# A change to a kernel

A Trainium2 kernel in raw Bass. Each change is traced through the code before it is run; then its result is given, and at the end why.

## The inputs

The reference program's inputs, by name, type and shape:

~~~text
x: float32 [6250, 256]
src: int32 [100000]
dst: int32 [100000]
edge_weight: float32 [100000]
L0_mix_W_qk: float32 [2, 256, 256]
L0_mix_b_qk: float32 [2, 256]
L0_mix_W_v: float32 [256, 256]
L0_mix_b_v: float32 [256]
L0_mix_gamma: float32 [256]
L0_mix_beta: float32 [256]
L0_ffn_gamma: float32 [256]
L0_ffn_beta: float32 [256]
L0_ffn_Wr: float32 [256, 8]
L0_ffn_br: float32 [8]
L0_ffn_W1: float32 [8, 256, 512]
L0_ffn_b1: float32 [8, 512]
L0_ffn_W2: float32 [8, 512, 256]
L0_ffn_b2: float32 [8, 256]
~~~

## The kernel

This version passes the check below. Parts that the changes do not touch are left out, as marked.

~~~python
from contextlib import ExitStack
import concourse.bass as bass
from concourse import mybir
F32 = mybir.dt.float32
BF16 = mybir.dt.bfloat16
I32 = mybir.dt.int32
U32 = mybir.dt.uint32
ALU = mybir.AluOpType
ACT = mybir.ActivationFunctionType
AX_X = mybir.AxisListType.X
P = 128
PI = 3.141592653589793
# ... lines 13 to 16 left out
def gnn_layer(nc, x, src, dst, edge_weight, W_qk, b_qk, W_v, b_v, bn_gamma, bn_beta,
              gamma, beta, Wr, br, W1, b1, W2, b2, out):
    N, D = x.shape
    NE = src.shape[0]
    NX, _, H = W1.shape
    KB = D // P
    NT = (N + P - 1) // P
    FULL = N // P
# ... lines 25 to 34 left out
    G = 3
    HALVES = tuple(tuple(range(h, min(h + 2, G))) for h in range(0, G, 2))
# ... lines 37 to 49 left out
    NGR, HG = NCH // CK, HC // CK
    HK, RK = 16, 10
    HS = HG * HK
    STEPS = HS + (NGR - HG) * RK
    WIDE = 3 * 2
    LEVELS = 6
# ... lines 56 to 63 left out
    TOKEN, MEAN, DEV, GATE = D, D + 1, D + 2, D + 3
    DM = D + 6
    DC = D + 2 * NX + 2
    AVG = D + 2 * NX
    NXF = 4
    QS = FULL // 4 + 1
# ... lines 70 to 73 left out
    with ctx:
# ... lines 75 to 87 left out
        R1 = sb("R1", [P, NT * DM])
# ... lines 89 to 134 left out
        chunk = Carve(R1)
        turned_rows = chunk(KB, G * P)
        assert chunk.at <= early_rows.at
        chunk.at = early_rows.at
# ... lines 139 to 153 left out
        LmI = chunk(G, P)
        Yt = chunk(G, P)
        Wc = chunk(G, P)
        Jt = chunk(G, P)
        chunk.at += (4 - G) * 14 * P
        at_both = chunk.at
        Both = chunk(G, D)
        chunk.at = at_both + 4 * D
        Bmat = chunk(G, D)
        Rt = chunk(G, D, dt=BF16)
        STm = chunk(G, D)
        GT = chunk(G, KB * P)
# ... lines 166 to 171 stand in the diff
        events_h = found_at(HC, BK * HREC)
        assert found_at.at <= 6 * 4 * D
        at_pick = found_at.at
        past_r, mask_r, picked_r = found_at(RB, BK + 1), found_at(RB, BK), found_at(RB, REC, BK)
        assert found_at.at <= at_both
        found_at.at = at_pick
        past_h, mask_h, picked_h = found_at(HC, BK + 1), found_at(HC, BK), found_at(HC, HREC, BK)
        assert found_at.at <= at_both
        found_at.at = at_pick
# ... lines 181 to 183 left out
        found_at.at = at_both
# ... lines 185 to 191 left out
        wk, wv, Pacc, wq, wqT, bn = [soft(KB, D) for _ in range(6)]
        bvB = soft(D)
        addrow = Pacc.rearrange("p k d -> p (k d)")[:, 0:DC]
        addhi = Pacc.rearrange("p k d -> p (k d)")[:, DC:DC + DC // 2].bitcast(BF16)
        turned0 = soft(KB, D)
# ... lines 197 to 208 left out
        before = tabled(CK * P)
# ... lines 210 to 216 left out
        Tc, Tm, Tb = [table(KB, STEPS) for _ in range(3)]
# ... lines 218 to 221 left out
        eqk = flat_Tm[:, 0:2 * HS].rearrange("p (g k) -> p g k", g=2)
        got = flat_Tb[:, 0:4 * HS].rearrange("p (g w k) -> p g w k", g=2, w=2)
        assert table.at <= 11 * D
# ... lines 225 to 231 stand in the diff
        w1c = [moe(KB, H) for _ in range(2)]
        xm = [moe(DM) for _ in range(2)]
        xmT = [moe(D) for _ in range(2)]
        hT = [moe(H // P, P) for _ in range(2)]
        yb = [moe(D) for _ in range(2)]
        rebuilt = [moe(D) for _ in range(2)]
        firsts = [moe(D) for _ in range(2)]
        b2t = [moe(D) for _ in range(2)]
        blend = [moe(D) for _ in range(2)]
        ident = sb("ident", [P, P])
# ... lines 242 to 244 left out
        ones = sb("ones", [P, P])
# ... lines 246 to 260 left out
        slotkey = sb("slotkey", [P, G])
# ... lines 262 to 269 left out
        ab = sb("ab", [P, G, 2])
        abo = sb("abo", [P, G, 2])
        mixab = sb("mixab", [P, 4, G])
        flush = sb("flush", [P, 2, KB])
# ... lines 274 to 276 left out
        Mrot = sb("Mrot", [P, KB, D])
        comb = sb("comb", [P, KB, DC])
        small = sb("small", [P, 16])
        unread = sb("unread", [P, 8])
        bq_c = sb("bq_c", [P, KB])
        bk_c = sb("bk_c", [P, KB])
        bng_c = sb("bng_c", [P, KB])
        bnb_c = sb("bnb_c", [P, KB])
        gam_c = sb("gam_c", [P, KB])
        bet_c = sb("bet_c", [P, KB])
        wr_s = sb("wr_s", [P, KB, NX])
        wrg = sb("wrg", [P, KB, NX])
        add_c = sb("add_c", [P, KB])
        stdv = sb("stdv", [P, NT])
        brB = sb("brB", [P, NX])
        b1c = sb("b1c", [P, NX, H // P])
        addparts = sb("addparts", [96, DC], BF16)
# ... lines 294 to 300 left out
        gsum = sb("gsum", [P, KB, QS])
        rsum = sb("rsum", [P, KB])
        n_groups_i = sb("n_groups_i", [1, 1], I32)
        mvl = sb("mvl", [P, KB, 2])
        lamstats = sb("lamstats", [P, KB, 6])
        csum = sb("csum", [P, KB])
# ... lines 307 to 324 left out
        zrow = sb("zrow", [P, DM])
# ... lines 326 to 342 left out
        bank = [twin_banks[i // 2][:, 512 * (i % 2):512 * (i % 2) + 512] for i in range(8)]
# ... lines 344 to 347 left out
        TB, apV, misc = bank[4], bank[5], bank[7]
        apM = [bank[6][:, 0:D], bank[5][:, D:2 * D]]
        S = {}
# ... lines 351 to 366 left out
            def link(ins):
                n[0] += 1
                ins.then_inc(s, 1)
                eng.wait_ge(s, n[0])
# ... lines 371 to 375 left out
        def settle(eng):
            eng.sem_inc(S["dve_settled"] if eng is nc.vector else S["pool_settled"], 1)
        def parts_of(v):
            return v[0:EVEN], v[EVEN:EP]
        def bcast_row(ap, n):
            return ap.rearrange("(a n) -> a n", a=1).broadcast_to([P, n])
# ... lines 382 to 384 left out
        c_t, c_o, c_cs, c_co, c_last, c_cz = [cur[:, i, :] for i in range(6)]
        RANGED, SUMMED, HEAD_SUMMED, TOTALLED, SPLIT, LOW_A, LOW_B, HIGH, HIST_READ, BLOCKS, PAIRED, PAIRS_READ, HEADED, PICKED, PLACED, GAM_IN, SCANNED, CARRIED, RESCALED, SCALED = range(1, 21)
        HEAD_IN, HEAD_ANGLES, ENDS, HEADS, NUMBERS_OUT, REST_ANGLES = range(1, 7)
# ... lines 388 to 393 stand in the diff
            return HK if g < HG else RK
        def cells_of(g):
            wh, wr = 2 + WIDE * HK, 2 + WIDE * RK
# ... lines 397 to 402 left out
        SPANS = ((0, HG, 0), (HG, 2 * HG, HS), (2 * HG, NGR, HS + HG * RK))
        def cells_view(span):
            g0, g1, _ = span
# ... lines 406 to 436 left out
        NG12 = FULL // 4
# ... lines 438 to 443 left out
        def _(sp):
# ... lines 445 to 449 left out
            def load_half(half):
                sp.dma_start(x_all[:, 4 * half:4 * half + 4, :], xg_src[:, 4 * half:4 * half + 4, :]).then_inc(S["xld0" + "ab"[half]], 16)
# ... lines 452 to 460 left out
            for dstt, s in ((wq, W_qk[0]), (wv, W_v)):
                sp.dma_start(dstt, s.rearrange("(k p) e -> p k e", p=P)).then_inc(S["wload"], 16)
            sp.dma_start(wr_s[:, :, :], Wr.rearrange("(k p) e -> p k e", p=P)).then_inc(S["wload"], 16)
            for dstt, s in ((bq_c, b_qk[0]), (bng_c, bn_gamma), (bnb_c, bn_beta), (gam_c, gamma), (bet_c, beta)):
                with nc.allow_non_contiguous_dma(reason="one column of a small vector"):
                    sp.dma_start(dstt[:, :], s.rearrange("(k p) -> p k", p=P)).then_inc(S["wload"], 16)
            for dstt, s, n in ((bvB, b_v, D), (brB, br, NX)):
                sp.dma_start(dstt[:, :], bcast_row(s, n)).then_inc(S["wload"], 16)
# ... lines 469 to 472 left out
            sp.dma_start(hrec_d[HP * HL:HP * HL + BK, :].rearrange("(o l) r -> o (l r)", o=1), zrow[0:1, 0:BK * HREC]).then_inc(S["hrec_out"], 16)
            sp.wait_ge(S["sines"], 4)
            for into, out_of in zip(parts_of(erec_d[0:NE, :].rearrange("(p l) r -> p (l r)", p=EP)), parts_of(erec.rearrange("p l r -> p (l r)"))):
                sp.dma_start(into, out_of).then_inc(S["erec_out"], 16)
# ... lines 477 to 479 left out
            sp.dma_start(incl_d[NB:NB + 1, :], zrow[0:1, 0:BL]).then_inc(S["incl_out"], 16)
            sp.wait_ge(S["edge_pool"], NUMBERS_OUT)
            with nc.allow_non_contiguous_dma(reason="four words per partition"):
                for into, out_of in zip(parts_of(ends_d), parts_of(inclc.rearrange("p (c l) -> p c l", l=BL)[:, :, BL - 1])):
                    sp.dma_start(into, out_of).then_inc(S["ends_out"], 16)
            sp.wait_ge(S["ends_out"], 32)
            sp.wait_ge(S["xn_ready"], 4)
            sp.dma_start(ends, ends_d.rearrange("a b -> (a b)").rearrange("(o n) -> o n", o=1).broadcast_to([P, NB])).then_inc(S["ends_in"], 16)
            for into, out_of in zip(parts_of(incl_out), parts_of(inclc[:, :])):
                sp.dma_start(into, out_of).then_inc(S["incl_out"], 16)
            sp.wait_ge(S["incl_out"], 48)
            sp.wait_ge(S["mix_acc"], NG12 + 1)
# ... lines 492 to 500 left out
            for c in range(2):
                r = c * HALF + NX * STRIDE
                sp.dma_start(send_d[r:r + P, :], zrow[:, :]).then_inc(S["zeros_out"], 16)
# ... lines 504 to 545 left out
        def _(pool):
# ... lines 547 to 779 left out
            pl = chain(pool, S["addparts_ok"])
# ... lines 781 to 844 left out
        def _(act):
            eps, eps_sq = small[:, 0:1], small[:, 12:13]
# ... lines 847 to 851 left out
            def norm_rows(q, b):
# ... lines 853 to 855 left out
                for t in range(nt):
                    tt = tile_at(q) + t
                    last = nc.scalar.activation(xng[b][0:r, t, :], x_all[0:r, bass.ds(tt, 1), :].rearrange("p a d -> p (a d)"), ACT.Identity,
                                                bias=nmr[0:r, bass.ds(tt, 1)], scale=rstd[0:r, bass.ds(tt, 1)])
                last.then_inc(S["xn_ready"], 1)
            def search():
                act.wait_ge(S["ends_in"], 16)
                for g in range(G):
                    last = nc.scalar.activation(junk[:, g, :], ends, ACT.Sign, bias=sought[:, g:g + 1], scale=-1.0,
                                                accum_out=seen[:, 0, g:g + 1])
                last.then_inc(S["blk_seen"], 1)
            def search_in():
                act.wait_ge(S["rows_in"], 16 * G)
                for g in range(G):
                    last = nc.scalar.activation(rows[:, g, :], rows[:, g, :], ACT.Sign, bias=sought[:, g:g + 1], scale=-1.0,
                                                accum_out=seen[:, 1, g:g + 1])
# ... lines 872 to 889 left out
            def exps(q):
# ... lines 891 to 894 left out
                for kb in range(KB):
                    last = nc.scalar.activation(ex[:, kb, 0:W], bank[2 + kb][:, 0:W], ACT.Exp,
                                                bias=ebias[:, kb:kb + 1], accum_out=gsum[:, kb, q:q + 1])
                last.then_inc(S["exp_done"], 1)
            unread_at = iter(range(8))
            def table_of(func):
                c = next(unread_at)
                nc.scalar.activation(unread[:, c:c + 1], small[:, 0:1], func)
            def edge_numbers():
                act.wait_ge(S["edges"], 96)
                for w, v in ((1, i_raw), (2, j_raw), (3, theta)):
                    nc.scalar.activation(erec[:, :, w], v, ACT.Copy).then_inc(S["sines"], 1)
            def edge_counts():
                act.wait_ge(S["edge_dve"], TOTALLED)
                nc.scalar.activation(erec[:, :, 0], incl, ACT.Identity, bias=sums4[0:EP, 0:1]).then_inc(S["sines"], 1)
            def pair_angles(k):
# ... lines 911 to 914 left out
                nc.scalar.activation(cn, cn, ACT.Sin, bias=small[:, 13:14], scale=-1.0).then_inc(S["angles_done"], 1)
# ... lines 916 to 955 left out
            nc.scalar.activation(h_cos, h_cos, ACT.Sin, bias=small[0:HP, 13:14], scale=-1.0).then_inc(S["sines"], 1)
# ... lines 957 to 982 left out
            nc.scalar.activation(cos_of[:, HC:NCH], cos_of[:, HC:NCH], ACT.Sin, bias=small[:, 13:14], scale=-1.0).then_inc(S["sines"], 1)
            search_in()
            def onehot_rows(c, m):
                if c == 0:
                    act.wait_ge(S["edge_dve"], PLACED)
                    act.wait_ge(S["mix_psum"], NG12 + 1)
                if c >= RING:
                    act.wait_ge(S["T_psum"], c - RING + 1)
# ... lines 991 to 1002 stand in the diff
                act.wait_ge(S["V_psum"], k * G + (g + 1))
                nc.scalar.activation(Vs[:, :], apV[:, 0:D], ACT.Copy).then_inc(S["V_done"], 1)
            def moved_GT(k):
                for h, gs in enumerate(HALVES):
                    act.wait_ge(S["GT_psum"], k * 2 + (h + 1))
                    nc.scalar.activation(GT[:, gs[0]:gs[-1] + 1, :], gb[h][:, 0:len(gs), :], ACT.Copy).then_inc(S["GT_done"], 1)
            def better(k, lv):
                into = Yt if lv < LEVELS - 1 else Jt
# ... lines 1011 to 1013 left out
                for hf, gs in enumerate(HALVES):
                    act.wait_ge(S["o2_psum"], k * NEWT + (2 * lv + hf + 1))
                    nc.scalar.activation(into[0:P - d, gs[0]:gs[-1] + 1, d:P], o2[hf][0:P - d, 0:len(gs), d:P], ACT.Copy).then_inc(S["Y_done"], 1)
            def left_of_L(k):
                act.wait_ge(S["Lready"], k + 1)
                nc.scalar.activation(Lleft[:, :, :], LmI[:, :, 0:P // 2], ACT.Copy).then_inc(S["Lleft_own"], 1)
            def inverse_so_far(k):
                act.wait_ge(S["Y_done"], k * NEWT + (2 * LEVELS))
                nc.scalar.activation(Jt[:, :, :], Yt[:, :, :], ACT.Copy).then_inc(S["Jt_own"], 1)
            def scaled(k, which, gs):
# ... lines 1024 to 1028 left out
                into, ones_, by = ((Bmat, Rt, c_cs), (Both, Ot, c_co))[which]
# ... lines 1030 to 1038 left out
            act.sem_inc(S["Y_done"], 2)
            act.wait_ge(S["empty_group"], 1)
            act.sem_inc(S["ST_ready"], 1)
            with loop(act, 0, n) as k:
# ... lines 1043 to 1049 left out
                scaled(k, 0, HALVES[1])
# ... lines 1051 to 1054 left out
                scaled(k, 1, HALVES[1])
                better(k, 4)
                inverse_so_far(k)
                last_writes(k)
                better(k, 5)
                pair_angles(k + 2)
# ... lines 1061 to 1071 stand in the diff
                dev = row_all[0:r, at:at + nt, DEV]
                for t in range(at, at + nt):
                    last = nc.scalar.activation(squares[0:r, t - at, :], row_all[0:r, t, 0:D], ACT.Square, bias=row_all[0:r, t, MEAN:MEAN + 1], scale=-1.0,
                                                accum_out=row_all[0:r, t, DEV:DEV + 1])
                last.then_inc(S["squared"], 1)
                act.wait_ge(S["squared"], q + 1)
                nc.scalar.activation(dev, dev, ACT.Sqrt, bias=eps_sq[0:r, :], scale=(1.0 + EPS) / D).then_inc(S["std_done"], 1)
            def normed(q, nt=4, r=P):
                act.wait_ge(S["scl_ready"], q + 1)
                for t in range(nt):
                    z = row_all[0:r, first_tile(q) + t, 0:D]
                    last = nc.scalar.activation(z, z, ACT.Identity, bias=shift[0:r, q % 2, t:t + 1], scale=scl[0:r, q % 2, t:t + 1])
# ... lines 1084 to 1090 left out
            for e in range(NX // 2, NX):
                r = act.value_load(ends_i[0:1, e:e + 1], min_val=0, max_val=2 * HALF - P)
                act.dma_start(send_d[bass.ds(r, P), :], zrow[:, :]).then_inc(S["pads1"], 16)
            act.wait_ge(S["wexp_need"], 1)
            nc.scalar.activation(wexp[:, :], topd[:, :], ACT.Exp).then_inc(S["wexp_done"], 1)
            def moe_in(i, b):
                act.wait_ge(S["xmT_psum"], i + 1)
                for kb in range(KB):
                    last = nc.scalar.activation(xmT[b][:, kb * P:(kb + 1) * P], bank[b][:, kb * P:(kb + 1) * P], ACT.Identity,
                                                bias=bet_c[:, kb:kb + 1], scale=gam_c[:, kb:kb + 1])
                last.then_inc(S["xmT_done"], 1)
            def moe_gelu(i, b):
                e = act.value_load(ttab[0:1, 0, bass.ds(i, 1)], min_val=0, max_val=NX - 1)
                at_least(act, S["y_psum"], i)
                for c in range(H // P):
# ... lines 1106 to 1110 left out
                    last = nc.scalar.activation(hT[b][:, c, :], bank[2 + 2 * b + c // 2][:, (c % 2) * P:(c % 2 + 1) * P], ACT.Gelu,
                                                bias=b1c[:, bass.ds(e, 1), c])
# ... lines 1113 to 1121 left out
            act.sem_inc(S["hT_done"], 1)
# ... lines 1123 to 1131 left out
        def _(dve):
# ... lines 1133 to 1136 left out
            own = chain(dve, S["dve_own"])
# ... lines 1138 to 1164 left out
            def maxima(q):
# ... lines 1166 to 1168 left out
                nc.vector.reduce_max(grp_m[:, :], twin_banks[1][:, :].rearrange("p (b n) -> p b n", b=KB)[:, :, 0:W], AX_X).then_inc(S["dve"], 1)
# ... lines 1170 to 1176 left out
                STT(ebias[:, :], bk_c[:, :], 1.0, now[:, :], ALU.mult, ALU.subtract).then_inc(S["ebias_ready"], 1)
# ... lines 1178 to 1399 left out
            def done(k, i, ins):
# ... lines 1401 to 1434 left out
            def find_last(k):
                dve.wait_ge(S["D_psum"], k + 1)
                STT(lastw, misc[:, G * KB:G * KB + G], 0.0, single, ALU.is_equal, ALU.mult).then_inc(S["swap_ready"], 1)
            def first_guess(k):
# ... lines 1439 to 1441 left out
                TT(Yt[:, :, :], TB[:, 0:G * P].rearrange("p (g n) -> p g n", g=G),
                   ident2.rearrange("p (a n) -> p a n", a=1).broadcast_to([P, G, P]), ALU.add).then_inc(S["Y_ready"], 1)
# ... lines 1444 to 1469 left out
            def apply_m(k, g):
                for kb in range(KB):
                    dve.wait_ge(S["M_psum"], k * (2 * G) + (2 * g + kb + 1))
                    last = STT(Mrot[:, kb, :], Mrot[:, kb, :], keep[:, g, kb:kb + 1], apM[kb], ALU.mult, ALU.add)
                last.then_inc(S["M_done"], 1)
            def kept(k):
                dve.wait_ge(S["M_done"], k * G + (G + 1))
# ... lines 1477 to 1479 left out
            def rank_rows(c):
# ... lines 1481 to 1484 left out
                STT(matched[:, g % 2, at:at + n], bank[5 + g % 2][:, 0:n], t_of[:, c:c + 1], before[:, CK * P - n:CK * P], ALU.is_equal, ALU.mult,
                    accum_out=rank[:, c:c + 1]).then_inc(S["rank_own"], 1)
            def onehot_rows(c):
                if c >= RING:
                    dve.wait_ge(S["T_psum"], c - RING + 1)
                TS(onehot[:, c % RING, :], col1b, t_of[:, c:c + 1], None, ALU.is_equal).then_inc(S["onehot_dve"], 1)
            def place_events(c):
# ... lines 1492 to 1495 left out
                STT(placed[:, c % RING_P, 2:2 + WIDE * K].rearrange("p (w k) -> p w k", w=WIDE), over_tiles(col0[:, 0:K], WIDE), rank[:, c:c + 1],
                    parts[:, c, :].rearrange("p (w a) -> p w a", a=1).broadcast_to([P, WIDE, K]), ALU.is_equal, ALU.mult).then_inc(S["placed_ok"], 1)
            def build_composites():
                tl = el
# ... lines 1500 to 1511 left out
                nc.vector.tensor_reduce(bad[:, 5:6], over.rearrange("p b g -> p (b g)"), AX_X, ALU.add).then_inc(S["pair_dve"], 1)
                nc.vector.memset(hist3[:, :, 0, 0], 1.0)
                nc.vector.memset(hist3[:, :, 1, 0], 0.0)
                for g0, g1, s0, s1, K in ((0, HG, 0, HS, HK), (HG, NGR, HS, STEPS, RK)):
                    n = g1 - g0
                    TT(Tm[:, :, s0:s1].rearrange("p b (g k) -> p b g k", k=K),
                       col0[:, 0:K].rearrange("p (b g k) -> p b g k", b=1, g=1).broadcast_to([P, KB, n, K]),
                       cells[:, :, g0:g1].rearrange("p b (g k) -> p b g k", k=1).broadcast_to([P, KB, n, K]), ALU.is_ge)
                TS(Tc, A, 3.0, None, ALU.is_ge)
                tl(STT(Tb, A, 3.0, A, ALU.is_lt, ALU.mult))
                tl(TT(Tm, Tm, Tb, ALU.add))
                TT(hist3[:, :, 2, 0:HS], Tc[:, :, 0:HS], Bv[:, :, 0:HS], ALU.mult)
                tl(STT(Tb, A, 3.0, Bv, ALU.is_lt, ALU.mult))
# ... lines 1525 to 1527 left out
                last.then_inc(S["pair_dve"], 1)
                dve.wait_ge(S["edge_pe"], OVERS)
                tl(nc.vector.tensor_reduce(bad[:, 7:8], bank[6][:, 0:KB], AX_X, ALU.add))
# ... lines 1531 to 1543 stand in the diff
                dve.wait_ge(S["edge_pe"], SWAPPED)
                abo = bank[5][:, 0:2 * G].rearrange("p (g w) -> p g w", w=2)
                TT(mixab[:, 1, :], co, abo[:, :, 1], ALU.mult)
                tl(TT(co, co, abo[:, :, 0], ALU.mult))
                tl(TT(cz, mixab[:, 0, :], mixab[:, 1, :], ALU.add))
                slow = bad[:, 8:9].bitcast(U32)
                tl(nc.vector.copy_predicated(fld[:, 2:5, :].rearrange("p a g -> p (a g)"), slow.broadcast_to([P, 3 * G]), neutral[:, 0:3 * G]))
                nc.vector.tensor_copy(flush[:, 0, :], hist3[:, :, 0, STEPS])
                tl(nc.vector.tensor_copy(flush[:, 1, :], hist3[:, :, 1, STEPS]))
                tl(nc.vector.copy_predicated(flush[:, :, :].rearrange("p a k -> p (a k)"), slow.broadcast_to([P, 2 * KB]), calm[:, :, :].rearrange("p a k -> p (a k)")))
                dve.sem_inc(S["pair_dve"], 1)
            mix_step(NG12 - 2)
# ... lines 1556 to 1561 stand in the diff
            event_rows()
            mix_step(NG12)
            dve.wait_ge(S["exp_done"], NG12 + 1)
            for kb in range(KB):
# ... lines 1566 to 1571 stand in the diff
            TS(before[:, (CK - 1) * P:CK * P], col0[:, 0:P], prow[:, :], None, ALU.is_lt)
            el(TS(col1b, col0[:, :], 1.0, None, ALU.add))
# ... lines 1574 to 1607 left out
            dve.wait_ge(S["mix_acc"], NG12 + 1)
            dve.sem_inc(S["M_done"], 1)
# ... lines 1610 to 1613 left out
            with loop(dve, 0, n) as k:
# ... lines 1615 to 1626 left out
                apply_m(k, 1)
                factor(k, 3)
                mark_latest(k1)
                apply_m(k, 2)
# ... lines 1631 to 1634 left out
                factor(k, 5)
                rows_read(k)
# ... lines 1637 to 1714 stand in the diff
            nc.vector.tensor_copy(comb[:, :, D:D + NX], bank[6][:, 0:KB * NX].rearrange("p (a e) -> p a e", a=KB)).then_inc(S["comb_dve"], 1)
            nc.vector.memset(ohb[:, :, :], 0.0)
            nc.vector.memset(topd[:, :], 0.0)
            xl = own
# ... lines 1719 to 1721 left out
            def sum_rows(q, nt=4, r=P):
# ... lines 1723 to 1734 left out
                dve.sem_inc(S["std_need"], 1)
# ... lines 1736 to 1746 left out
            def choose(q, nt=4, r=P):
# ... lines 1748 to 1761 left out
                dve.sem_inc(S["msk_ready"], 1)
# ... lines 1763 to 1779 left out
            dve.sem_inc(S["wexp_need"], 1)
            place_rows(NG12, *group(NG12))
            tl = own
# ... lines 1783 to 1796 left out
            nc.vector.tensor_reduce(entry[:, :], walk[:, :, :], AX_X, ALU.add).then_inc(S["entry_ready"], 1)
# ... lines 1798 to 1801 left out
            dve.sem_inc(S["tiles_ready"], 1)
            def make_gates():
# ... lines 1804 to 1809 left out
                dve.sem_inc(S["gates_ok"], 1)
# ... lines 1811 to 1889 left out
        def _(pe):
            link = chain(pe, S["pe"])
            mm, tr = nc.tensor.matmul, nc.tensor.transpose
# ... lines 1893 to 1962 left out
            def turn_back():
                pe.wait_ge(S["edge_dve"], RESCALED)
                mm(misc[:, 3 * P:3 * P + NCH], gam_T, ident[0:NCH, 0:NCH], start=True, stop=True)
                mm(misc[:, 3 * P + NCH:3 * P + 2 * NCH], pair_T, ident[0:NCH, 0:NCH], start=True, stop=True).then_inc(S["edge_pe"], 1)
# ... lines 1967 to 1995 left out
            def apply_v(k, g):
                pe.wait_ge(S["M_done"], k * G + (g + 1))
# ... lines 1998 to 2001 left out
            def apply_m(k, g):
                pe.wait_ge(S["V_done"], k * G + (g + 1))
                if g == 0:
                    pe.wait_ge(S["GT_done"], k * 2 + 2)
                    pe.wait_ge(S["ST_ready"], k + 1)
                for rb in range(KB):
                    mm(apM[rb], STm[:, g, rb * P:(rb + 1) * P], Vs[:, :], start=True, stop=True).then_inc(S["M_psum"], 1)
# ... lines 2009 to 2024 left out
            def transform(k):
                pe.wait_ge(S["M_done"], k * G + 1)
# ... lines 2027 to 2060 left out
            def spread_rows(g):
# ... lines 2062 to 2065 left out
                for i in range(CK):
                    c = CK * g + i
                    last = mm(bank[5 + g % 2][:, i * P:(i + 1) * P], rows16[:, c:c + 1].broadcast_to([P, P]), identb[:, :], start=True, stop=True)
                last.then_inc(S["row_psum"], 1)
            def put_events(c):
# ... lines 2071 to 2073 left out
                pe.wait_ge(S["placed_ok"], c + 1)
                pe.wait_ge(S["onehot_dve"] if by_vector(c) else S["onehot_ok"], (c + 1) // 4 if by_vector(c) else c + 1 - c // 4)
                for kb in range(KB):
# ... lines 2077 to 2091 stand in the diff
                    spread_rows(g + 2)
            pe.wait_ge(S["pair_dve"], FULL_ROWS)
            mm(bank[6][:, 0:KB], ones[:, :], bad[:, 5:7], start=True, stop=True).then_inc(S["edge_pe"], 1)
            pe.wait_ge(S["pair_dve"], ROWS_OF)
            pe.wait_ge(S["pair_dve"], HISTORY)
            for h in range(2):
                for g in HALVES[h]:
                    for kb in range(KB):
                        last = mm(bank[2 + h][:, (g % 2) * 3 * HS:(g % 2 + 1) * 3 * HS].rearrange("p (w k) -> p w k", w=3),
                                  turned_rows[:, kb, g * P:(g + 1) * P], hist3[:, kb, :, 0:HS], start=(kb == 0), stop=(kb == KB - 1))
                last.then_inc(S["edge_pe"], 1)
# ... lines 2103 to 2110 stand in the diff
            with loop(pe, 0, n) as k:
                transform(k)
                residual(k, 0)
# ... lines 2114 to 2117 left out
                apply_m(k, 0)
# ... lines 2119 to 2122 left out
                apply_m(k, 1)
# ... lines 2124 to 2126 left out
                apply_m(k, 2)
                residual(k, 4)
                better(k, 4)
                residual(k, 5)
                count_writes(k)
                count_later(k + 1)
# ... lines 2133 to 2194 stand in the diff
                              start=(a == 0), stop=(a == KB - 1))
            last.then_inc(S["comb_pe"], 1)
            pe.wait_ge(S["parts_made"], 1)
            pe.wait_ge(S["comb_dve"], 3)
            def sum_pe(q, h):
# ... lines 2200 to 2203 left out
                for t in range(2 * h, min(2 * h + 2, nt)):
                    into = sums[j % 3][0:r, t % 2, :]
# ... lines 2206 to 2268 left out
            pe.sem_inc(S["y_psum"], 1)
# ... lines 2270 to 2294 left out
~~~

## The check

Each version is built for the chip and then run in the instruction-level simulator with its race detector on. The run must end, and the outputs must be finite and agree with the reference within bounds. A version can fail by a data race, a semaphore race, a deadlock, NaN or inf, wrong values, a read of memory that it has not written, or a refusal by the build. The simulator fills memory that was never written with NaN and refuses most reads of bytes that still belong to an earlier tile.

## Change 1, to the kernel above

~~~diff
--- before.py
+++ after.py
@@ -166,6 +166,8 @@
         Vs = chunk(D)
         ident2 = chunk(P)
         col0b = chunk(D, dt=BF16)
+        PT, base_T = [chunk(KB, D) for _ in range(2)]
+        lam = R1[:, at_both - KB * D:at_both].rearrange("p (k d) -> p k d", k=KB)
         found_at = Carve(R1)
         found_at.at = 3 * 4 * D
         events_r = found_at(RC, BK * REC)
@@ -225,7 +227,6 @@
         late = Carve(R4)
         xt = [late(4, D) for _ in range(2)]
         squares = late(4, D)
-        PT, lam = [squares[:, 2 * i:2 * i + 2, :] for i in range(2)]
         Lleft = squares[:, 3, 0:G * P // 2].rearrange("p (g n) -> p g n", g=G)
         moe = Carve(R2)
         b2B = moe(NX, D)
@@ -388,6 +389,9 @@
         HIST, BASES, PAIR_SUMS, TURNED, ROW, BACK, TURNED_BACK, OVERS, U_A, U_B, SWAPPED = range(1, 12)
         ROWS_OF, FULL_ROWS, HISTORY, SCALES, FLUSHED = range(1, 6)
         PERF, ANGLES = 15, 9
+        TOTALS, P_TURNED, WQ_TURNED, VALUES, ROW_ADDED, LOGIT_ADDED, BASE = range(1, 8)
+        P_MOVED, WQ_MOVED, LAM_ROOTS = range(7, 10)
+        AT_SUMS, AT_ADD, AT_LOGITS = 480, 496, 500
         LATE_COL = 3584
         half_c = PB // 2
         def ranks_of(g):
@@ -991,12 +995,26 @@
                 nc.scalar.activation(onehot[:, c % RING, :], col0[:, :], ACT.Abs, bias=not_t[:, c:c + 1]).then_inc(S["abs_own"], 1)
                 act.wait_ge(S["abs_own"], m)
                 nc.scalar.activation(onehot[:, c % RING, :], onehot[:, c % RING, :], ACT.Relu, bias=1.0, scale=-1.0).then_inc(S["onehot_ok"], 1)
+            def turned_back(into, done):
+                act.wait_ge(S["pe"], done)
+                nc.scalar.activation(into, TB.rearrange("p (a b) -> p a b", a=KB), ACT.Copy).then_inc(S["act"], 1)
             for c in range(NCH):
                 if not by_vector(c):
                     onehot_rows(c, c + 1 - c // 4)
+                if c == 9:
+                    turned_back(PT, P_TURNED)
+                if c == 18:
+                    turned_back(wqT, WQ_TURNED)
                 if c == 24:
                     pair_angles(0)
             pair_angles(1)
+            table_of(ACT.Sqrt)
+            act.wait_ge(S["lamstats_ok"], 1)
+            nc.scalar.activation(small[:, 4:6], mvl[:, :, 1], ACT.Sqrt, bias=eps).then_inc(S["act"], 1)
+            act.wait_ge(S["lamstats_ok"], 2)
+            for kb in range(KB):
+                last = nc.scalar.activation(bn[:, kb, :], lam[:, kb, :], ACT.Identity, bias=small[:, 10 + kb:11 + kb], scale=small[:, 8 + kb:9 + kb])
+            last.then_inc(S["bn_ok"], 1)
             act.wait_ge(S["ngroups"], 1)
             n = act.value_load(n_groups_i[0:1, 0:1], min_val=1, max_val=4 * NE)
             def apply_v(k, g):
@@ -1061,11 +1079,10 @@
             moved_GT(n)
             apply_v(n, 0)
             apply_v(n, 1)
-            act.wait_ge(S["lamstats_ok"], 1)
-            nc.scalar.activation(small[:, 4:6], small[:, 6:8], ACT.Sqrt, bias=eps).then_inc(S["act"], 1)
+            act.wait_ge(S["pe"], BASE)
+            nc.scalar.activation(base_T, bank[1].rearrange("p (a b) -> p a b", a=KB), ACT.Copy).then_inc(S["comb_moved"], 1)
             apply_v(n, 2)
-            act.wait_ge(S["pe"], 5)
-            nc.scalar.activation(comb[:, :, 0:D], bank[0].rearrange("p (a b) -> p a b", a=KB), ACT.Copy).then_inc(S["comb_moved"], 1)
+            table_of(ACT.Sqrt)
             def norms(q, nt=4, r=P):
                 act.wait_ge(S["std_need"], q + 1)
                 at = first_tile(q)
@@ -1531,13 +1548,42 @@
                 tl(TT(bad[:, 7:8], bad[:, 7:8], bad[:, 0:1], ALU.add))
                 tl(TS(bad[:, 8:9], bad[:, 7:8], 0.5, None, ALU.is_gt))
                 TS(n_groups_i[:, :], bad[0:1, 8:9], float(RAWS), 1.0, ALU.mult, ALU.add).then_inc(S["ngroups"], 1)
-                for h, gs in enumerate(HALVES):
-                    m, at = len(gs), slice(gs[0], gs[-1] + 1)
-                    dve.wait_ge(S["edge_pe"], (U_A, U_B)[h])
-                    u = bank[2 + h][:, 0:3 * HS * m].rearrange("p (g w k) -> p g w k", g=m, w=3)
-                    tl(TT(eqk[:, 0:m], u[:, :, 2, :], slotkey[:, at].rearrange("p (g a) -> p g a", a=1).broadcast_to([P, m, HS]), ALU.is_equal))
-                    tl(TT(got[:, 0:m], u[:, :, 0:2, :], eqk[:, 0:m].rearrange("p g (a k) -> p g a k", a=1).broadcast_to([P, m, 2, HS]), ALU.mult))
-                    tl(nc.vector.tensor_reduce(ab[:, at, :], got[:, 0:m], AX_X, ALU.add))
+                dve.wait_ge(S["pe"], VALUES)
+                for kb in range(KB):
+                    last = STT(lam[:, kb, :], TB[:, kb * D:(kb + 1) * D], rsum[:, kb:kb + 1], bvB[:, :], ALU.mult, ALU.add)
+                tl(last)
+                for kb in range(KB):
+                    last = nc.vector.bn_stats(lamstats[:, kb, :], lam[:, kb, :])
+                tl(last)
+                for kb in range(KB):
+                    last = nc.vector.bn_aggr(mvl[:, kb, :], lamstats[:, kb, :])
+                last.then_inc(S["lamstats_ok"], 1)
+                def of_half(h):
+                    m, at = len(HALVES[h]), slice(HALVES[h][0], HALVES[h][-1] + 1)
+                    return m, at, bank[2 + h][:, 0:3 * HS * m].rearrange("p (g w k) -> p g w k", g=m, w=3)
+                def own_keys(h):
+                    m, at, u = of_half(h)
+                    return TT(eqk[:, 0:m], u[:, :, 2, :], slotkey[:, at].rearrange("p (g a) -> p g a", a=1).broadcast_to([P, m, HS]), ALU.is_equal)
+                def own_values(h):
+                    m, at, u = of_half(h)
+                    return TT(got[:, 0:m], u[:, :, 0:2, :], eqk[:, 0:m].rearrange("p g (a k) -> p g a k", a=1).broadcast_to([P, m, 2, HS]), ALU.mult)
+                def own_sums(h):
+                    m, at, u = of_half(h)
+                    return nc.vector.tensor_reduce(ab[:, at, :], got[:, 0:m], AX_X, ALU.add)
+                bn_scale, bn_shift = small[:, 8:10], small[:, 10:12]
+                dve.wait_ge(S["edge_pe"], U_A)
+                tl(own_keys(0))
+                tl(own_values(0))
+                tl(own_sums(0))
+                dve.wait_ge(S["act"], LAM_ROOTS)
+                nc.vector.reciprocal(bn_scale, small[:, 4:6])
+                dve.wait_ge(S["edge_pe"], U_B)
+                tl(own_keys(1))
+                TT(bn_scale, bn_scale, bng_c[:, :], ALU.mult)
+                tl(own_values(1))
+                STT(bn_shift, mvl[:, :, 0], -1.0, bn_scale, ALU.mult, ALU.mult)
+                tl(own_sums(1))
+                TT(bn_shift, bn_shift, bnb_c[:, :], ALU.add).then_inc(S["lamstats_ok"], 1)
                 dve.sem_inc(S["pair_dve"], 1)
                 TT(mixab[:, 0, :], cs, ab[:, :, 1], ALU.mult)
                 tl(TT(cs, cs, ab[:, :, 0], ALU.mult))
@@ -1556,6 +1602,10 @@
             for kb in range(KB):
                 last = nc.vector.tensor_copy(Mrot[:, kb, kb * P:(kb + 1) * P], ident[:, :])
             last.then_inc(S["M_ready"], 1)
+            dve.wait_ge(S["wload"], 16 * 10)
+            for kb in range(KB):
+                last = TS(wrg[:, kb, :], wr_s[:, kb, :], gam_c[:, kb:kb + 1], None, ALU.mult)
+            last.then_inc(S["wrg_ok"], 1)
             dve.wait_ge(S["xn_ready"], NG12 + 1)
             pick_head()
             mix_step(NG12 - 1)
@@ -1566,6 +1616,7 @@
                 last = nc.vector.tensor_tensor_scan(gsum[:, kb, :], shrink[:, kb, :], gsum[:, kb, :], 0.0, ALU.mult, ALU.add)
             el(last)
             weighted_sum(NG12)
+            nc.vector.reciprocal(rsum[:, :], gsum[:, :, QS - 1])
             nc.vector.tensor_copy(rows16, t_of)
             nc.vector.memset(placed[:, :, 0:2], 1.0)
             nc.vector.memset(before[:, 0:(CK - 1) * P], 1.0)
@@ -1637,78 +1688,38 @@
                 find_last(k1)
                 kept(k)
                 first_guess(k1)
-            link = own
-            dve.wait_ge(S["wload"], 16 * 10)
-            for kb in range(KB):
-                last = TS(wrg[:, kb, :], wr_s[:, kb, :], gam_c[:, kb:kb + 1], None, ALU.mult)
-            last.then_inc(S["wrg_ok"], 1)
-            link(nc.vector.reciprocal(rsum[:, :], gsum[:, :, QS - 1]))
-            dve.wait_ge(S["mix_acc"], NG12 + 1)
-            for kb in range(KB):
-                last = TS(Pacc[:, kb, :], Pacc[:, kb, :], rsum[:, kb:kb + 1], None, ALU.mult)
-            link(last)
-            dve.sem_inc(S["pn_ok"], 1)
             pl = own
             pl(nc.vector.memset(comb[:, :, AVG:DC], 0.0))
-            pl(nc.vector.memset(addparts[:, :], 0.0))
-            dve.wait_ge(S["pe"], 2)
-            link(nc.vector.tensor_copy(PT, bank[0].rearrange("p (a b) -> p a b", a=KB)))
-            dve.sem_inc(S["pT_ok"], 1)
-            apply_m(n, 0)
-            link(nc.vector.tensor_copy(wqT, bank[1].rearrange("p (a b) -> p a b", a=KB)))
-            pl(nc.vector.memset(addrow[:, D + NX:DC], 0.0))
-            dve.wait_ge(S["pe"], 3)
+            nc.vector.memset(addparts[:, :], 0.0)
+            nc.vector.memset(addrow[:, D + NX:DC], 0.0)
+            dve.wait_ge(S["pe"], ROW_ADDED)
+            nc.vector.tensor_copy(add_c[:, :], misc[:, AT_ADD:AT_ADD + KB])
             for kb in range(KB):
-                last = TT(lam[:, kb, :], bank[2][:, kb * D:(kb + 1) * D], bvB[:, :], ALU.add)
-            link(last)
-            for kb in range(KB):
-                last = nc.vector.bn_stats(lamstats[:, kb, :], lam[:, kb, :])
-            link(last)
-            for kb in range(KB):
-                last = nc.vector.bn_aggr(mvl[:, kb, :], lamstats[:, kb, :])
-            link(last)
-            link(nc.vector.tensor_copy(small[:, 6:8], mvl[:, :, 1]))
-            dve.sem_inc(S["lamstats_ok"], 1)
-            apply_m(n, 1)
-            dve.wait_ge(S["act"], 7)
-            link(nc.vector.reciprocal(small[:, 8:10], small[:, 4:6]))
-            link(TT(small[:, 8:10], small[:, 8:10], bng_c[:, :], ALU.mult))
-            for kb in range(KB):
-                last = TS(lam[:, kb, :], lam[:, kb, :], mvl[:, kb, 0:1], small[:, 8 + kb:9 + kb], ALU.subtract, ALU.mult)
-            link(last)
-            for kb in range(KB):
-                last = TS(bn[:, kb, :], lam[:, kb, :], bnb_c[:, kb:kb + 1], None, ALU.add)
-            link(last)
-            dve.sem_inc(S["bn_ok"], 1)
-            apply_m(n, 2)
-            dve.wait_ge(S["M_done"], n * G + (G + 1))
-            for kb in range(KB):
-                last = TS(Mrot[:, kb, :], Mrot[:, kb, :], flush[:, 0, kb:kb + 1], None, ALU.mult)
-            link(last)
-            link(TT(Mrot[:, :, D - 1], Mrot[:, :, D - 1], flush[:, 1, :], ALU.add))
-            dve.sem_inc(S["M_done"], 1)
-            dve.wait_ge(S["pe"], 4)
-            pl(nc.vector.tensor_copy(add_c[:, :], bank[3][:, 2 * NX:2 * NX + KB]))
-            for kb in range(KB):
-                last = STT(comb[:, kb, D + NX:AVG], bank[3][:, 0:NX], -1.0 / D, wrg[:, kb, :], ALU.mult, ALU.add)
-            pl(last)
-            dve.sem_inc(S["setup_own"], 1)
-            pl(TT(brB[:, :], bank[3][:, NX:2 * NX], brB[:, :], ALU.add))
-            pl(nc.vector.tensor_copy(addrow[:, 0:D], bank[2][:, 0:D]))
+                last = STT(comb[:, kb, D + NX:AVG], misc[:, AT_SUMS:AT_SUMS + NX], -1.0 / D, wrg[:, kb, :], ALU.mult, ALU.add)
+            last.then_inc(S["setup_own"], 1)
+            TT(brB[:, :], misc[:, AT_SUMS + NX:AT_SUMS + 2 * NX], brB[:, :], ALU.add)
+            pl(nc.vector.tensor_copy(addrow[:, 0:D], misc[:, P:P + D]))
             pl(nc.vector.tensor_reduce(addrow[:, AVG:AVG + 1], addrow[:, 0:D], AX_X, ALU.add))
             pl(TS(addrow[:, AVG:AVG + 1], addrow[:, AVG:AVG + 1], 1.0 / D, None, ALU.mult))
-            dve.wait_ge(S["pe"], 6)
-            nc.vector.tensor_copy(addrow[:, D:D + NX], bank[7][:, 0:NX]).then_inc(S["addrow_ok"], 1)
+            apply_m(n, 0)
+            dve.wait_ge(S["pe"], LOGIT_ADDED)
+            nc.vector.tensor_copy(addrow[:, D:D + NX], misc[:, AT_LOGITS:AT_LOGITS + NX]).then_inc(S["addrow_ok"], 1)
+            apply_m(n, 1)
+            dve.wait_ge(S["comb_moved"], 1)
+            TT(base_T[:, :, D - 1], base_T[:, :, D - 1], flush[:, 1, :], ALU.add).then_inc(S["comb_dve"], 1)
+            apply_m(n, 2)
             dve.wait_ge(S["recs_in"], n * (16 * G) + 3 * 16 * G)
             dve.wait_ge(S["flds_ready"], n + 2)
             dve.wait_ge(S["Y_ready"], n + 1)
-            dve.wait_ge(S["pe"], 7)
-            TT(turned0, bank[1].rearrange("p (a b) -> p a b", a=KB), Mrot[:, :, :], ALU.add).then_inc(S["combT_ok"], 1)
+            dve.wait_ge(S["comb_dve"], 1)
+            dve.wait_ge(S["M_done"], n * G + (G + 1))
+            for kb in range(KB):
+                last = STT(turned0[:, kb, :], Mrot[:, kb, :], flush[:, 0, kb:kb + 1], base_T[:, kb, :], ALU.mult, ALU.add)
+            last.then_inc(S["combT_ok"], 1)
             dve.wait_ge(S["comb_pe"], 1)
-            dve.wait_ge(S["comb_moved"], 1)
-            TT(comb[:, :, 0:D], comb[:, :, 0:D], TB.rearrange("p (a b) -> p a b", a=KB), ALU.add).then_inc(S["comb_dve"], 1)
-            dve.wait_ge(S["comb_dve"], 1)
-            nc.vector.tensor_reduce(csum[:, :], comb[:, :, 0:D], AX_X, ALU.add).then_inc(S["comb_dve"], 1)
+            for kb in range(KB):
+                last = STT(comb[:, kb, 0:D], TB[:, kb * D:(kb + 1) * D], 1.0, zrow[:, 0:D], ALU.mult, ALU.add, accum_out=csum[:, kb:kb + 1])
+            last.then_inc(S["comb_dve"], 1)
             dve.wait_ge(S["comb_dve"], 2)
             TS(comb[:, :, AVG], csum[:, :], 1.0 / D, None, ALU.mult)
             dve.wait_ge(S["comb_pe"], 2)
@@ -2077,15 +2088,63 @@
                     last = mm(bank[2 * half + kb][:, at:at + w], onehot[:, c % RING, kb * P:(kb + 1) * P], placed[:, c % RING_P, 0:w],
                               start=(i == 0), stop=(i == CK - 1))
                 last.then_inc(S["T_psum"], 1)
+            def turn_weights(src_):
+                for a in range(KB):
+                    for b in range(KB):
+                        last = tr(TB[:, b * D + a * P:b * D + (a + 1) * P], src_[:, a, b * P:(b + 1) * P], ident[:, :])
+                last.then_inc(S["pe"], 1)
+            def values():
+                pe.wait_ge(S["act"], WQ_MOVED)
+                for db in range(KB):
+                    for kb in range(KB):
+                        last = mm(TB[:, db * D:(db + 1) * D], PT[:, kb, db * P:(db + 1) * P], wv[:, kb, :],
+                                  start=(kb == 0), stop=(kb == KB - 1))
+                last.then_inc(S["pe"], 1)
+            def router_sums():
+                pe.wait_ge(S["wrg_ok"], 1)
+                for kb in range(KB):
+                    mm(misc[:, AT_SUMS:AT_SUMS + NX], ones[:, :], wrg[:, kb, :], start=(kb == 0), stop=(kb == KB - 1))
+                for kb in range(KB):
+                    mm(misc[:, AT_SUMS + NX:AT_SUMS + 2 * NX], bet_c[:, kb:kb + 1].broadcast_to([P, P]), wr_s[:, kb, :], start=(kb == 0), stop=(kb == KB - 1))
+            def added_row():
+                pe.wait_ge(S["bn_ok"], 1)
+                for kb in range(KB):
+                    mm(misc[:, P:P + D], bq_c[:, kb:kb + 1].broadcast_to([P, P]), bn[:, kb, :],
+                       start=(kb == 0), stop=(kb == KB - 1))
+                for rb in range(KB):
+                    for kb in range(KB):
+                        last = mm(misc[:, AT_ADD + rb:AT_ADD + rb + 1], bn[:, kb, rb * P:(rb + 1) * P], bq_c[:, kb:kb + 1],
+                                  start=(kb == 0), stop=(kb == KB - 1))
+                last.then_inc(S["pe"], 1)
+            def added_logits():
+                pe.wait_ge(S["setup_own"], 1)
+                for a in range(KB):
+                    last = mm(misc[:, AT_LOGITS:AT_LOGITS + NX], add_c[:, a:a + 1].broadcast_to([P, P]), comb[:, a, D + NX:AVG],
+                              start=(a == 0), stop=(a == KB - 1))
+                last.then_inc(S["pe"], 1)
+            def base_rows(rb):
+                for kb in range(KB):
+                    last = mm(bank[1][:, rb * D:(rb + 1) * D], bn[:, kb, rb * P:(rb + 1) * P], wqT[:, kb, :],
+                              start=(kb == 0), stop=(kb == KB - 1))
+                return last
             spread_rows(0)
             turn_factors()
             chunk_totals()
             chunk_starts()
             turn_back()
             spread_rows(1)
+            pe.wait_ge(S["mix_acc"], NG12 + 1)
+            turn_weights(Pacc)
+            pe.wait_ge(S["wload"], 16 * 10)
             for g in range(NGR):
                 for i in range(CK):
                     put_events(CK * g + i)
+                if g == 3:
+                    pe.wait_ge(S["act"], P_MOVED)
+                    turn_weights(wq)
+                if g == 6:
+                    values()
+                    router_sums()
                 if g == 7:
                     spread_targets(0)
                 if g + 2 < NGR:
@@ -2103,8 +2162,9 @@
             pe.wait_ge(S["pair_dve"], SCALES)
             mm(bank[5][:, 0:2 * G], swapper[:, :], ab[:, :, :].rearrange("p g w -> p (g w)"), start=True, stop=True).then_inc(S["edge_pe"], 1)
             pe.wait_ge(S["ngroups"], 1)
-            for _ in range(14):
+            for _ in range(6):
                 mm(bank[6][:, 0:P], ident[:, :], ident[:, :], start=True, stop=True)
+            added_row()
             turn_L(0)
             count_later(0)
             n = pe.value_load(n_groups_i[0:1, 0:1], min_val=1, max_val=4 * NE)
@@ -2133,62 +2193,20 @@
                 turn_L(k + 1)
                 better(k, 5)
             transform(n)
-            pe.wait_ge(S["wload"], 16 * 10)
-            pe.wait_ge(S["pn_ok"], 1)
-            for src_, bk in ((Pacc, 0), (wq, 1)):
-                for a in range(KB):
-                    for b in range(KB):
-                        last = tr(bank[bk][:, b * D + a * P:b * D + (a + 1) * P], src_[:, a, b * P:(b + 1) * P], ident[:, :])
-            last.then_inc(S["pe"], 1)
             apply_v(n, 0)
-            def values(db):
-                for kb in range(KB):
-                    last = mm(bank[2][:, db * D:(db + 1) * D], PT[:, kb, db * P:(db + 1) * P], wv[:, kb, :],
-                              start=(kb == 0), stop=(kb == KB - 1))
-                return last
-            pe.wait_ge(S["pT_ok"], 1)
-            values(0)
+            added_logits()
             apply_m(n, 0)
-            values(1).then_inc(S["pe"], 1)
+            base_rows(0)
             apply_v(n, 1)
-            pe.wait_ge(S["wrg_ok"], 1)
-            for kb in range(KB):
-                mm(bank[3][:, 0:NX], ones[:, :], wrg[:, kb, :], start=(kb == 0), stop=(kb == KB - 1))
-            for kb in range(KB):
-                mm(bank[3][:, NX:2 * NX], bet_c[:, kb:kb + 1].broadcast_to([P, P]), wr_s[:, kb, :], start=(kb == 0), stop=(kb == KB - 1))
             apply_m(n, 1)
+            base_rows(1).then_inc(S["pe"], 1)
             apply_v(n, 2)
             apply_m(n, 2)
-            pe.wait_ge(S["bn_ok"], 1)
-            for rb in range(KB):
-                for kb in range(KB):
-                    mm(bank[3][:, 2 * NX + rb:2 * NX + rb + 1], bn[:, kb, rb * P:(rb + 1) * P], bq_c[:, kb:kb + 1],
-                       start=(kb == 0), stop=(kb == KB - 1))
-            for kb in range(KB):
-                last = mm(bank[2][:, 0:D], bq_c[:, kb:kb + 1].broadcast_to([P, P]), bn[:, kb, :],
-                          start=(kb == 0), stop=(kb == KB - 1))
-            last.then_inc(S["pe"], 1)
-            for ib in range(KB):
-                for kb in range(KB):
-                    last = mm(bank[0][:, ib * D:(ib + 1) * D], wqT[:, kb, ib * P:(ib + 1) * P], bn[:, kb, :],
-                              start=(kb == 0), stop=(kb == KB - 1))
-            last.then_inc(S["pe"], 1)
-            pe.wait_ge(S["setup_own"], 1)
-            for a in range(KB):
-                last = mm(bank[7][:, 0:NX], add_c[:, a:a + 1].broadcast_to([P, P]), comb[:, a, D + NX:AVG],
-                          start=(a == 0), stop=(a == KB - 1))
-            last.then_inc(S["pe"], 1)
-            for rb in range(KB):
-                for kb in range(KB):
-                    last = mm(bank[1][:, rb * D:(rb + 1) * D], bn[:, kb, rb * P:(rb + 1) * P], wqT[:, kb, :],
-                              start=(kb == 0), stop=(kb == KB - 1))
-            last.then_inc(S["pe"], 1)
-            pe.wait_ge(S["M_done"], n * G + (G + 2))
+            pe.wait_ge(S["combT_ok"], 1)
             for a in range(KB):
                 for b in range(KB):
-                    last = tr(TB[:, b * D + a * P:b * D + (a + 1) * P], Mrot[:, a, b * P:(b + 1) * P], ident[:, :])
+                    last = tr(TB[:, b * D + a * P:b * D + (a + 1) * P], turned0[:, a, b * P:(b + 1) * P], ident[:, :])
             last.then_inc(S["comb_pe"], 1)
-            pe.wait_ge(S["combT_ok"], 1)
             for ib in range(KB):
                 for a in range(KB):
                     last = mm(bank[6][:, ib * NX:(ib + 1) * NX], turned0[:, a, ib * P:(ib + 1) * P], comb[:, a, D + NX:AVG],
~~~

### Trace

1. The diff, hunk by hunk.
 - R1 carve: `PT, base_T` become two `[KB, D]` chunks, and `lam` becomes the last `KB * D` words below `at_both`. The views in `squares` go.
 - Constants: stage numbers for `S["pe"]` (1..7) and `S["act"]` (7..9), and columns 480, 496, 500 of one bank.
 - ACT: `turned_back` at c = 9 and c = 18 (reads TB, bank 4), a Sqrt of `mvl`, and `bn` from `lam`, all before the loop. After the loop, `base_T` is copied from bank 1.
 - DVE after `ngroups`: `lam`, its statistics, and the halves interleaved with `bn_scale` and `bn_shift`.
 - DVE earlier: `wrg` and the reciprocal into `rsum`.
 - DVE tail: reads of `misc` (bank 7), `apply_m` three times, `turned0`, `comb`, `csum`.
 - PE: new helpers, weight work inside the group loop, `added_row` before the loop, logits and base rows after it.

2. Sizes. The tail uses `misc[:, P:P + D]` as the added row and `AT_SUMS + 2 * NX` up to `AT_ADD`; 496 - 480 = 16 permits NX = 8. `bank[...].rearrange("p (a b) -> p a b", a=KB)` gives 512 columns, so KB = 2 and D = 256. The row is columns 128..383, sums 480..495, add 496..497, logits 500..507. All fit in 512 fp32 and do not overlap each other. `turn_back` writes from 384 to 384 + 2·NCH, and the lines setting NCH are left out; 32 chunks would end at 448.

3. Semaphore `pe`. The old tail waited for 2 after the first transposes, so one increment came earlier (TOTALS). New order on PE: `turn_weights(Pacc)` 2, `turn_weights(wq)` 3, `values` 4, `added_row` 5, `added_logits` 6, `base_rows(1)` 7. These match the constants. For `act`, the old Sqrt made 7, so six increments preceded it; the new ones are PT 7, wqT 8, Sqrt 9. The places of the six are left out, but the numbers agree if they come first.

4. Can the group loop deadlock? If CK = 4, PE at g = 3 has consumed onehots to c = 15 and waits `P_MOVED`. ACT moves PT after c = 9, needing only `P_TURNED`, issued before the loop. At c = 18 ACT waits `WQ_TURNED`, which PE issues at g = 3, requiring nothing of ACT beyond 15. At g = 6 PE has consumed past ACT's c = 18, so `WQ_MOVED` arrives. No cycle.

5. TB reuse. Pacc's transpose is read by ACT before `P_MOVED`, and PE waits for it before writing wq's. `values` waits `WQ_MOVED` before its overwrite. DVE reads the product into `lam` before `lamstats_ok`; `turn_L(0)` comes after `added_row`, which waits `bn_ok`, itself behind the `lam` reads. The write order holds for whichever bank `turn_L` uses.

6. Normalisation. `reciprocal(rsum...)` follows `el(last)` for the scans, and `rsum` is read many linked instructions later. The STT gives P·wv·rsum + bvB; row scaling commutes with the product, so the removed Pacc scaling is replaced. `bn_scale = 1/std * gamma`; `tl(own_values(1))` lies between its TT and the STT that makes `bn_shift`, and `tl(own_sums(1))` before the last TT. Each wait is on a later DVE instruction, which covers the unlinked one before it. The affine `scale * lam + (beta - mean * scale)` is right.

7. Does `lam` lie over live words? `chunk.at += (4 - G) * 14 * P` leaves 1792 unused words below `at_both` with G = 3, and `lam` takes 512 of them. The `found_at` pick buffers may also reach there, as only `<= at_both` is asserted; their prologue uses are left out, so this stays open. The same holds for the number of `table_of` calls against `iter(range(8))`.

8. Deadlock between DVE and ACT before the loop: DVE waits `LAM_ROOTS`; ACT makes it after `lamstats_ok` 1, which DVE gave before. ACT then waits `lamstats_ok` 2, given by DVE's last TT, which needs nothing later from ACT. It closes at `TT(bn_shift, ...).then_inc(S["lamstats_ok"], 1)`.

9. Bank 7 across the loop. `added_row` leaves columns 128..383 and 496..497 filled, and `find_last` shows the loop using `misc[:, G * KB:G * KB + G]`, columns 6..8. A `start=True` clears written bits over the bank, not data (the Trainium skill, PSUM page), and the finished groups receive no more adds. The values survive such writes.

10. Bank 7 in the tail. DVE: the copy to `add_c`, then the STT into `comb` with `last.then_inc(S["setup_own"], 1)`. Two more reads of bank 7 follow: `TT(brB[:, :], misc[:, AT_SUMS + NX:...], ...)` and `tensor_copy(addrow[:, 0:D], misc[:, P:P + D])`. On PE, `added_logits` does only `pe.wait_ge(S["setup_own"], 1)` and then writes `misc[:, AT_LOGITS:AT_LOGITS + NX]`. Does anything order the two later DVE reads with that matmul? The increment is attached to the STT, ahead of both reads. The PE instruction before is `apply_v(n, 0)`, whose visible wait is `M_done >= n * G + 1`, met from the loop; its left-out lines sit before any `apply_m(n, 0)` on DVE, which is issued after these reads. `setup_own` at 1 therefore lets PE write while DVE is reading. Bytes are disjoint (500..507 against 488..495 and 128..383), but all are bank 7 and all 128 partitions. The PSUM page states that two engines on one bank and quadrant at once is a collision even at disjoint columns. In the removed code the logits went to bank 7 while those reads were of banks 3 and 2, so the early increment was harmless there.

11. Does a later wait cover it? DVE's `dve.wait_ge(S["pe"], LOGIT_ADDED)` orders only the reverse direction, and the `pl(...)` waits hold back DVE alone. The pair stays unordered. Whether the two meet in time depends on when PE leaves `apply_v(n, 0)`: a PE already waiting on `setup_own` starts just as the TT starts.

12. Remaining tail. `base_rows` fills bank 1 and ACT copies after `BASE`. `comb_dve` counts 1 (`base_T`), 2 (`csum`), 3 (the router columns), meeting PE's wait for 3. `turned0 = flush * Mrot + base_T` waits `comb_dve` 1 and the last `M_done`; PE's transposes wait `combT_ok`. The removed extra `M_done` increment goes with the removed `n * G + (G + 2)` wait. `comb` from the transpose of `turned0` equals the old sum. Legality: each STT has at most one PSUM tensor.

13. Weighing. Arithmetic, counts and waits agree. The one fault reached is the unordered bank-7 pair, `added_logits` against the `brB` and `addrow` reads. It is an ordering that no line supplies, though whether the two meet depends on arrival times. The left-out overlap questions of step 7 are weaker. The forecast is a PSUM bank conflict, reported as a data race.

Verdict before the run: it fails with a data race (chance of passing: 33 in 100).

### Result

The version failed with a data race.

~~~text
PsumBankConflict: PSUM bank conflict (core 0): PE WRITE(banks3) and the earlier DVE READ(banks3) both use PSUM bank 7, partitions 0-31, and nothing orders them: the earlier instruction is DVE instruction #583 and engine PE is only synchronized with DVE instructions through #581.
Prior Instruction I-3949 : DVE TensorCopy out=[dt.float32@R4_set+4096:[[6912, 128], [1, 256]]] in=[dt.float32@banks3_set+640:[[1024, 128], [1, 256]]]  update:S[s_dve_own]++1
Current Instruction I-6033 :  PE Matmult wait:S[s_setup_own]>=1 out=[dt.float32@banks3_set+1012:[[1024, 128], [1, 8]]] in=[dt.float32@comb_set+264:[[548, 128], [1, 8]], dt.float32@add_c_set:[[2, 128], [0, 128]]] start_tensor_calc=True stop_tensor_calc=False tile_size=(128, 128) tile_position=(0, 0) 
~~~

## Trying a fix

Step 10 found this fault. The PE Matmult I-6033, waiting on `s_setup_own` >= 1, is `added_logits`; DVE #583 is the `addrow` TensorCopy, read from bank 7. PE is ordered only through #581, the STT carrying the increment, so #582, the `brB` TT, is exposed too.

~~~diff
--- before.py
+++ after.py
@@ -1697,7 +1697,7 @@
             for kb in range(KB):
                 last = STT(comb[:, kb, D + NX:AVG], misc[:, AT_SUMS:AT_SUMS + NX], -1.0 / D, wrg[:, kb, :], ALU.mult, ALU.add)
-            last.then_inc(S["setup_own"], 1)
             TT(brB[:, :], misc[:, AT_SUMS + NX:AT_SUMS + 2 * NX], brB[:, :], ALU.add)
             pl(nc.vector.tensor_copy(addrow[:, 0:D], misc[:, P:P + D]))
+            dve.sem_inc(S["setup_own"], 1)
             pl(nc.vector.tensor_reduce(addrow[:, AVG:AVG + 1], addrow[:, 0:D], AX_X, ALU.add))
             pl(TS(addrow[:, AVG:AVG + 1], addrow[:, AVG:AVG + 1], 1.0 / D, None, ALU.mult))
~~~

`pl` waits for the `addrow` copy, the last of the bank-7 reads, before DVE raises `setup_own`, so the matmul follows them all and still finds `add_c` and `comb` written. The count stays one. No cycle arises: the DVE lines before it need only `ROW_ADDED`, given before the loop, and PE reaches `added_logits` without the tail's `apply_m(n, 0)`. A later conflict on a reused bank or overlap in R1, hidden so far, is the remaining risk. Chance of passing: 82 in 100.

The patched version passed the check.

The run confirms that raising `setup_own` after the `addrow` copy's wait lets the kernel pass in the simulator; the patched version was not run on a chip. This cures the fault. It gives up the overlap of `added_logits` with the `brB` TT and the `addrow` copy, keeping the packing into bank 7. The DVE copy of `AT_LOGITS` also reads bank 7 later, ordered by `LOGIT_ADDED`.

## Why change 1 failed

The deciding rule is in the message and on the Trainium skill's PSUM page: two engines must not use one bank and quadrant at the same time, disjoint columns included. Before the change, separate banks kept these reads apart from the logits matmul. On a chip, if the accesses coincide, the page gives `PSUM_COLLISION` and mostly wrong reads; this was not run there.

The trace in hindsight. Step 10 decided it. Step 1 is false in "The views in `squares` go": those of `PT` and `lam` go, while `Lleft` stays a view of `squares`. Step 4 assumes "CK = 4", whose defining line is left out; step 3's six earlier `act` increments and step 7's overlap and `table_of` counts also rest on left-out lines. The patched version passes with those parts unchanged, so the simulator met no fault in them; a chip was not run.

To carry over. When results that were read from separate PSUM banks are packed into one bank, check that some wait orders the next matmul into that bank after the completion of every earlier read of it by another engine in the same quadrants, even where the columns are disjoint. An increment attached to an instruction ahead of the last such read does not order that read.
